# A change to a kernel

A Trainium2 kernel in raw Bass. Each change is traced through the code before it is run; then its result is given, and at the end why.

## The inputs

From the reference program:

~~~python
kernel_name = 'mk_flamingo_gated_d1_seqx_r8_ee8ec2'
~~~

The reference program's inputs, by name, type and shape:

~~~text
x: float32 [32, 128, 128]
ctx_1024: float32 [32, 128, 128]
g_xattn: float32 [1]
g_ffn: float32 [1]
L0_xattn_Wqkv: float32 [128, 384]
L0_xattn_bqkv: float32 [384]
L0_xattn_Wqkv_aux: float32 [128, 384]
L0_xattn_bqkv_aux: float32 [384]
L0_xattn_Wo: float32 [128, 128]
L0_xattn_bo: float32 [128]
L0_xattn_g: float32 [16]
L0_ffn_gate_w: float32 [64, 128]
L0_ffn_gate_bias: float32 [64]
L0_ffn_We_gate: float32 [64, 128, 64]
L0_ffn_We_up: float32 [64, 128, 64]
L0_ffn_We_down: float32 [64, 64, 128]
L0_ffn_Ws_gate: float32 [128, 64]
L0_ffn_Ws_up: float32 [128, 64]
L0_ffn_Ws_down: float32 [64, 128]
~~~

## The kernel

This version passes the check below. Parts that the changes do not touch are left out, as marked.

~~~python
from contextlib import ExitStack
import concourse.bass as bass
from concourse import mybir
F32 = mybir.dt.float32
F32R = mybir.dt.float32r
BF16 = mybir.dt.bfloat16
FP16 = mybir.dt.float16
ALU = mybir.AluOpType
ACT = mybir.ActivationFunctionType
AXX = mybir.AxisListType.X
P = 128
H, DH = 16, 8
PART = 3
Q_AT = (1, 2, 0)
K_AT = (1, 2, 0)
ROWS_S = 6 * DH
SHIFT = 60
# ... lines 18 to 29 stand in the diff
NG, TG, TK = 8, 4, 8
ROUTE_SCALE = 2.5
LOW, MARK, LOWER, HIGH = -3.0e38, -3.2e38, -3.4e38, 3.0e38
class Map:
    def __init__(self, nc, base, end):
        self.nc, self.at, self.end = nc, base, end
    def __call__(self, name, shape, dt):
        size = {F32: 4, F32R: 4, BF16: 2, FP16: 2}[dt]
        for n in shape[1:]:
            size *= n
        t = self.nc.alloc_sbuf_tensor_at(name, shape, dt, offset=self.at)
        self.at += (size + 31) // 32 * 32
        assert self.at <= self.end, (name, self.at, self.end)
        return t
def wait(eng, sem, value):
    if isinstance(value, int) and value <= 0:
        return
    eng.wait_ge(sem, value)
def wait_tick(nc, sem, value, tick):
    wait(nc.vector, sem, value)
    if not isinstance(value, int):
        nc.vector.tensor_copy(tick[0:1, 1:2], tick[0:1, 0:1])
def build(nc, x, ctx, g_xattn, g_ffn, Wqkv, bqkv, Wqkv_aux, bqkv_aux, Wo, bo, g_head,
          gate_w, gate_bias, We_gate, We_up, We_down, Ws_gate, Ws_up, Ws_down, out):
    NB = x.shape[0]
    CH = 2
    TC = CH * P
# ... lines 57 to 64 left out
    with ExitStack() as ctx_:
# ... lines 66 to 68 left out
        (b01, two_banks), (b23, wide), (rest_of_banks, _) = banks(0, 2), banks(2, 2), banks(4, 4)
        psum = b01 + b23 + rest_of_banks
        names = {}
        def sem(name):
            names[name] = ctx_.enter_context(nc.semaphore(name))
            return names[name]
# ... lines 75 to 85 left out
        NP = NEX // 2
# ... lines 87 to 101 left out
        cw_base = keep.at
# ... lines 103 to 126 left out
def attention(nc, sem, m, m_cw, psum, v):
    wide, two_banks = v["wide"], v["two_banks"]
# ... lines 129 to 136 left out
    NB, CH, TC = v["NB"], v["CH"], v["TC"]
    gw_in, gbias, xld, g_in, xl_in = v["gw_in"], v["gbias"], v["xld"], v["g_in"], v["xl_in"]
    NC = NB // CH
    BODY = 2 * CH
    LOOPS = NB // BODY
    NST = 3
    NX = 6
    HALF = P // 2
    HH = H // 2
# ... lines 146 to 148 left out
    for i in range(NST):
        base = m.at
        stack_q.append(m(f"stack_q{i}", [P, HH, CH, P], BF16))
        stack_k.append(m(f"stack_k{i}", [P, HH, CH, 2, P], BF16))
        if i == late % NST:
            m_late = Map(nc, base, m.at)
        if i == (late + 1) % NST:
            hhi_at = base
        if i == (late + 2) % NST:
            hlo_at = base
    kones = m("kones", [P, 4], BF16)
    x_at = m.at
    xin = [m(f"xin{i}", [P, CH, P], F32) for i in range(NX)]
    cin_at = m.at
    cin = [m(f"cin{i}", [P, CH, P], F32) for i in range(2)]
    stats = m("stats", [P, CH, 6], F32)
    mv = m("mv", [P, CH, 2], F32)
    var = m("var", [P, CH], F32)
    rstd = m("rstd", [P, CH], F32)
    eps = m("eps", [P, CH], F32)
    nshift = m("nshift", [P, CH], F32)
    mhalf = m("mhalf", [P, CH], F32)
    xn = m("xn", [P, CH, P], F32)
    xcT_at = m.at
    xcT = [m(f"xcT{i}", [P, 2, TC], F32) for i in range(2)]
    full_q = m_cw("full_q", [P, CH, P], F32)
    full_k = m_cw("full_k", [P, CH, 2, P], F32)
    parts_q = [m_cw(f"parts_q{i}", [P, PART, CH * P], BF16) for i in range(2)]
    parts_k = [m_cw(f"parts_k{i}", [P, PART, 2 * CH * P], BF16) for i in range(2)]
    rest = m("rest", [P, TC], F32)
# ... lines 179 to 184 stand in the diff
    osb = m("osb", [P, 4, P], F32)
    rden = m("rden", [P, H, 2], F32)
    att = m("att", [P, 2, H, DH], F32)
    attT = m("attT", [P, 2, P], F32)
    wob = attT
    wqkv = m("wqkv", [P, 3, P], F32)
    wqkva = m("wqkva", [P, 3, P], F32)
    wqk = m("wqk", [P, 3, P], F32)
    wo = m("wo", [P, 2, P], F32)
    ones = m("ones", [P, P], F32)
    zero = m("zero", [P, 1], F32)
    bcol = m("bcol", [P, 3], F32)
    bv = m("bv", [P, 2], F32)
    bo_row = m("bo_row", [P, P], F32)
    gc = m("gc", [P, 2], F32)
    ge = m("ge", [P, 2], F32)
    scale = float(DH) ** -0.5
    K = 4
    T = K * P
    EPG = E // NG
    f_xn = m_late("f_xn", [P, K, P], F32)
# ... lines 206 to 217 left out
    f_gtop = m("f_gtop", [P, K, 2, NG], F32)
    f_grest = m_late("f_grest", [P, K, NG], F32)
    f_best = m_late("f_best", [P, K, TK], F32)
    f_rep = m_late("f_rep", [P, K, E], F32)
    f_wsel, f_wnorm = f_masked, f_rep
    f_wT = m_late("f_wT", [NEX, T], F32)
    warm = m("warm", [P, 1], F32)
    s_bank, st_bank, o_bank, misc = psum[0:2], psum[2:4], psum[4:6], psum[6:8]
    GR = K * NG
    f_sig_p = s_bank[0][:, 0:K * E]
    f_sc_p = s_bank[0][:, K * E:K * E + 4 * GR].rearrange("p (g e) -> p g e", e=4)
    def spare(first, n):
        return s_bank[1][:, first * GR:(first + n) * GR].rearrange("p (g e) -> p g e", e=n)
    f_top_p, f_low_p, f_mid_b = spare(0, 2), spare(2, 2), spare(4, 2)
    f_tb_p, f_lb_p, f_top_c, f_mid_c, f_pen_p = (spare(6 + n, 1) for n in range(5))
    f_wsum_p = s_bank[1][:, 11 * GR:11 * GR + K]
    c_in, w_qkv_in, gate_in, wo_in = (sem(n) for n in ("biases_loaded", "wqkv_loaded", "gates_loaded", "wo_loaded"))
    ident_ok, ident_step = sem("ident_ready"), sem("ident_step")
    kones_ok, kones_rows = sem("ones_ready"), sem("kones_rows_ready")
    v_zero = sem("v_cleared")
    tanh_ok = sem("tanh_ready")
# ... lines 239 to 244 stand in the diff
    var_eps, shift_ok = sem("ln_var_eps"), sem("ln_shift")
    t_mm, t_ev = sem("transposes_done"), sem("xcT_ready")
    qk_mm, ka_mm, v_mm = sem("qk_projected"), sem("ka_projected"), sem("v_projected")
    q_ev, k_ev, ka_ev, v_ev = sem("q_copied"), sem("k_copied"), sem("ka_copied"), sem("v_ready")
    hi_ok, rest_ok, mid_ok, lo_ok = sem("parts_hi"), sem("parts_rest"), sem("parts_mid"), sem("parts_low")
    q_st = [sem(f"q_parts_stored{i}") for i in range(2)]
    k_st = [sem(f"k_parts_stored{i}") for i in range(2)]
    q_first, k_first = sem("first_q_parts_stored"), [sem(f"first_k_parts_stored{c}") for c in range(CH)]
    stk0 = [[sem(f"first_stack_half{a}_loaded{c}") for c in range(CH)] for a in range(2)]
    stk = [[sem(f"stack_half{a}_loaded{i}") for i in range(NST)] for a in range(2)]
    s_mm, mx_ok = sem("scores_for_max"), sem("max_taken")
    nm_neg, nm_hi, nm_ok, nm_mm, nm_ev = (sem(n) for n in (
        "max_negated", "nmax_hi", "nmax_ready", "nmax_transposed", "nmaxT_ready"))
    neg = misc[1][:, P:P + 4 * HH].rearrange("p (e h) -> p e h", h=HH)
    shift, shift_zero = sem("shift_rows_loaded"), sem("shift_rows_cleared")
    stack_clear = sem("stacks_cleared")
    st_mm, p_ok, pv_ok = sem("shifted_scores"), sem("p_ready"), sem("pv_done")
    o_ev, ot_mm, rd_ok, at_ok = sem("o_copied"), sem("o_transposed"), sem("rden_ready"), sem("att_ready")
    at_mm, at_ev, wo_mm = sem("att_transposed"), sem("attT_ready"), sem("wo_done")
    xb_ok, x2_ok = sem("xres_biased"), sem("x2_ready")
    x2_st = v["x2_st"]
# ... lines 266 to 276 left out
    q_v = q_d.rearrange("n s (d h) c t -> n (s d) (h c t)", d=DH)
    q0_v = q0_d.rearrange("c s (d h) t -> c (s d) (h t)", d=DH)
    k0_v = k0_d.rearrange("c s (d h) a t -> c (s d) (h a t)", d=DH)
    k_v = k_d.rearrange("n s (d h) c a t -> n (s d) (h c a t)", d=DH)
# ... lines 281 to 288 left out
                + [(n, c, r) for n in (LIGHT, LIGHT + 1) for c, r in ((0, 0), (1, 0), (1, 3))]
                + [(NC - 1, c, r) for c, r in ((0, 1), (0, 2), (0, 3), (1, 0), (1, 1))])
    assert len(SPLIT_AT) == NP
    ROUTE_AT = {(2, 1): (0, 1 / 4), (2, 3): (2 / 4, 3 / 4, 1), (2, 4): (2, 3), (2, 5): (4, 5), (2, 6): (6, 7),
                (2, 7): (8,), (3, 3): (9, 10), (3, 4): (11, 12), (3, 5): (13,)}
    STATS_AT = ((2, 7), (3, 3), (3, 5))
    def pair_raw(q):
        return w_raw[:, 0:3:2 if q == NP - 1 else 1, q, :]
    def pair_lo(q):
        return w_lo[:, 0:3:2 if q == NP - 1 else 1, q, :]
    def pair_hi(q):
        return w_hi[:, q, 0:3:2 if q == NP - 1 else 1, :]
    one = lambda a: a.rearrange("(a n) -> a n", a=1)
    col = lambda a: a.rearrange("(n a) -> n a", a=1)
    def q_of(n):
        own = stack_q[n % NST][:]
        return own if n else own.rearrange("p h c t -> p (h c t)").rearrange("p (c h t) -> p h c t", c=CH, h=HH)
    def k_of(n):
        own = stack_k[n % NST][:]
        return own if n else own.rearrange("p h c a t -> p (h c a t)").rearrange("p (c h a t) -> p h c a t", c=CH, h=HH, a=2)
    def weight_loads(sp):
# ... lines 310 to 318 stand in the diff
        bias = (v["bqkv"], v["bqkv_aux"])[a][2 * P:3 * P]
        eng.dma_start(bv[:, a:a + 1], col(bias), allow_slow_non_contiguous=True).then_inc(gate_in, 16)
        eng.dma_start(wo[:, a, :], v["Wo"]).then_inc(wo_in, 16)
    def on_sp(sp):
        def load_x(n):
            wait(sp, x2_ok, CH * (n - NX + 1))
            sp.dma_start(xin[n % NX][:], x_v[n]).then_inc(x_in[n % NX], 16)
            wait(sp, t_ev, n - 1)
            sp.dma_start(cin[n % 2][:], c_v[n]).then_inc(x_in[n % NX], 16)
        def store_q(n, i):
            wait(sp, lo_ok, SPLITS * n + 1)
            sp.dma_start(q_d[n].rearrange("s p c t -> p s (c t)"), parts_q[i][:]).then_inc(q_st[i], 16)
        def store_k(n, i):
            wait(sp, lo_ok, SPLITS * (n + 1))
            sp.dma_start(k_d[n].rearrange("s p c a t -> p s (c a t)"), parts_k[i][:]).then_inc(k_st[i], 16)
        def load_products(to, rows, keys, half, width, done):
            own = rows[:, half * width:(half + 1) * width]
            mixed = own if keys else own[DH:]
            step = DH if keys else 0
            sp.dma_start(to[0:4 * DH], bass.AP(mixed.tensor, mixed.offset,
                                               [[2 * width, 2 * DH], [step * 2 * width, 2], [1, width]])).then_inc(done, 16)
            plain = own[DH:3 * DH] if keys else own[0:2 * DH]
            sp.dma_start(to[4 * DH:6 * DH], plain).then_inc(done, 16)
        def load_stack_q(n):
            s = n % NST
            wait(sp, st_mm, UNITS * CH * (n - NST + 1))
            wait(sp, q_st[n % 2], 16 * ((n + 1) // 2))
            for half in (1, 0):
                load_products(stack_q[s][PARTS_AT[half]:PARTS_AT[half] + ROWS_S].rearrange("p h c t -> p (h c t)"),
                              q_v[n], False, half, HH * TC, stk[half][s])
        def load_stack_k(n):
            s = n % NST
            wait(sp, st_mm, UNITS * CH * (n - NST + 1))
            wait(sp, k_st[n % 2], 16 * ((n + 1) // 2))
            for half in (1, 0):
                load_products(stack_k[s][PARTS_AT[half]:PARTS_AT[half] + ROWS_S].rearrange("p h c a t -> p (h c a t)"),
                              k_v[n], True, half, 2 * HH * TC, stk[half][s])
# ... lines 356 to 364 left out
        def load_first(c):
            wait(sp, q_first, 32)
            for half in (1, 0):
                load_products(q_of(0)[PARTS_AT[half]:PARTS_AT[half] + ROWS_S, :, c].rearrange("p h t -> p (h t)"),
                              q0_v[c], False, half, HH * P, stk0[half][c])
            wait(sp, k_first[c], 16)
            for half in (1, 0):
                load_products(k_of(0)[PARTS_AT[half]:PARTS_AT[half] + ROWS_S, :, c].rearrange("p h a t -> p (h a t)"),
                              k0_v[c], True, half, 2 * HH * P, stk0[half][c])
# ... lines 374 to 386 left out
        def small_weights(j):
            if j == 0:
                sp.dma_start(gw_in[:], v["gate_w"]).then_inc(g_in, 16)
                sp.dma_start(gbias[:], one(v["gate_bias"]).to_broadcast([P, E])).then_inc(g_in, 16)
# ... lines 391 to 403 left out
        sp.dma_start(tg_f[:], one(v["g_ffn"]).to_broadcast([P, 1])).then_inc(gate_in, 16)
        sp.dma_start(bo_row[:], one(v["bo"]).to_broadcast([P, P])).then_inc(wo_in, 16)
# ... lines 406 to 419 left out
        def body(g, last):
            for j in range(2):
# ... lines 422 to 424 left out
                if not last:
                    if n == 0:
                        sp.wait_ge(stack_clear, NST)
# ... lines 428 to 469 left out
    def on_pool(pool):
# ... lines 471 to 476 left out
        pool.memset(mhalf[:], -0.5).then_inc(kones_ok, 1)
        pool.memset(ones[:], 1.0).then_inc(kones_ok, 1)
        pool.memset(zero[:], 0.0).then_inc(kones_ok, 1)
        pool.memset(eps[:], EPS).then_inc(kones_ok, 1)
        pool.wait_ge(kones_ok, 4)
# ... lines 482 to 494 left out
        def split(n, half, c):
            e, i = SPLITS * n + half * (c + 1), n % 2
            at = slice(0, TC) if half == 0 else slice(c * TC, (c + 1) * TC)
            src = (full_q[:].rearrange("p c t -> p (c t)"), full_k[:].rearrange("p c a t -> p (c a t)"))[half][:, at]
            hi, mid, low = ((parts_q, parts_k)[half][i][:, (Q_AT, K_AT)[half][s], at] for s in range(PART))
            unit = ones[:, 0:1].to_broadcast([P, TC])
# ... lines 501 to 521 left out
        def clear_shift(b):
            n, c = b // CH, b % CH
            wait(pool, st_mm, UNITS * (b + 1))
            none = zero[64:68, 0:1].unsqueeze(1).to_broadcast([4, HH, P // 2])
            pool.tensor_tensor(q_of(n)[64:68, :, c, :].bitcast(F32), none, none,
                               ALU.add).then_inc(shift_zero, 1)
            wait(pool, shift_zero, b + 1)
# ... lines 529 to 533 left out
        def clear_v(i):
            pool.memset(V[i][:], 0.0).then_inc(v_zero, 1)
            pool.wait_ge(v_zero, 3 * i + 1)
            pool.memset(V[i][:, 0, :, :, DH], 1.0).then_inc(v_zero, 1)
            pool.memset(V[i][:, 1, :, :, 2 * DH + 1], 1.0).then_inc(v_zero, 1)
# ... lines 539 to 548 left out
        for half in range(2):
# ... lines 550 to 552 left out
        for half in range(2):
# ... lines 554 to 571 left out
        def weights_done(n):
            return sum(at[0] <= n if n >= LIGHT else at[:2] <= (n, 0) for at in SPLIT_AT)
        def body(g, left):
            for j in range(2):
                n, b = 2 * g + j, BODY * g + CH * j
                if 0 < n and b - 1 + CH * NST < NB:
# ... lines 578 to 584 left out
                    pool.wait_ge(st_mm, UNITS * b)
                    pool.wait_ge(xb_ok, n + 1)
                    pool.memset(f_wT[E:NEX, :], 1.0).then_inc(fc_ok, 1)
                    pool.wait_ge(fc_ok, 3)
                if left == 1 and j == 1:
                    first_root()
                early = [q for q in range(weights_done(n - 1), weights_done(n)) if SPLIT_AT[q][0] < n]
                for q in early:
                    rest_of(q)
                if n + 4 < NC:
                    root_and_shift(n + 4)
                for q in range(weights_done(n - 1) + len(early), weights_done(n)):
                    rest_of(q)
                if n + 3 < NC:
                    splits(n + 3)
        for g in range(LOOPS - 2):
            body(g, 2)
        body(LOOPS - 2, 1)
        body(LOOPS - 1, 0)
    def on_act(act):
        gate_side(act, 0)
# ... lines 606 to 617 stand in the diff
        def clear_last_stack():
            act.wait_ge(kones_rows, 1)
            clear_stack_q(NST - 1)
            for a in range(2):
                one_col = kones[:, 2 * a:2 * a + 2].bitcast(F32).unsqueeze(1).unsqueeze(1).to_broadcast([P, HH, CH, P // 2])
                ins = act.activation(stack_k[NST - 1][:, :, :, a, :].bitcast(F32), one_col, ACT.Copy)
            ins.then_inc(stack_clear, 1)
        def gates():
            act.wait_ge(gate_in, 16 * 6)
            act.activation(ge[:], gc[:], ACT.Exp, scale=-1.0).then_inc(cstep_a, 1)
            act.activation(tg_x[:], tg_x[:], ACT.Tanh).then_inc(tanh_ok, 1)
            act.activation(tg_f[:], tg_f[:], ACT.Tanh).then_inc(tanh_ok, 1)
        def evac_t(n, i):
            wait(act, t_mm, n + 1)
            act.activation(xcT[i][:].rearrange("p a t -> p (a t)"), misc[1][:], ACT.Copy).then_inc(t_ev, 1)
        def copy_q(n):
            wait(act, qk_mm, n + 1)
            wait(act, lo_ok, SPLITS * (n - 1) + 1)
            act.activation(full_q[:], misc[0][:, 0:TC].rearrange("p (c t) -> p c t", c=CH),
                           ACT.Identity, bias=bcol[:, 0:1]).then_inc(q_ev, 1)
        def copy_k(n):
            wait(act, lo_ok, SPLITS * n)
            act.activation(full_k[:, :, 0, :], misc[0][:, TC:2 * TC].rearrange("p (c t) -> p c t", c=CH),
                           ACT.Identity, bias=bcol[:, 1:2]).then_inc(k_ev, 1)
        def copy_first_ka(n):
            wait(act, ka_mm, n + 1)
            act.activation(full_k[:, :, 1, :], misc[0][:, 0:TC].rearrange("p (c t) -> p c t", c=CH),
                           ACT.Identity, bias=bcol[:, 2:3]).then_inc(ka_ev, 1)
        def copy_v(n, i):
            wait(act, v_mm, n + 1)
            for a in range(2):
                c0 = a * (DH + 1)
                ins = act.activation(V[i][:, a, :, :, c0:c0 + DH],
                                     misc[0][:, a * TC:(a + 1) * TC].rearrange("p (c h d) -> p c h d", h=H, d=DH),
                                     ACT.Copy)
# ... lines 653 to 656 left out
        def exps(b, r):
            pair = ROUNDS * b + r
            wait(act, st_mm, 2 * (pair + 1))
            wait(act, pv_ok, 2 * (pair + 1 - RP))
            act.activation(prob[pair % RP][:].rearrange("p u k -> p (u k)"), wide[:], ACT.Exp,
# ... lines 662 to 669 left out
        def copy_o(b, par):
            wait(act, pv_ok, UNITS * (b + 1))
            wait(act, ot_mm, b)
            act.activation(osb[:].rearrange("p u q -> p (u q)"), o_bank[par][:], ACT.Copy).then_inc(o_ev, 1)
        def copy_att(b, par):
            wait(act, at_mm, b + 1)
            wait(act, wo_mm, b)
            act.activation(attT[:].rearrange("p a q -> p (a q)"), o_bank[par][:, 0:2 * P], ACT.Copy).then_inc(at_ev, 1)
        def high_of(q):
            act.activation(pair_hi(q), pair_raw(q), ACT.Copy).then_inc(cv_hi, 1)
        def first_gate():
            act.wait_ge(fg_mm, 1)
            act.activation(gwT[:], misc[0][:, 0:E], ACT.Copy).then_inc(fg_ev, 1)
        def first_norm(half):
            act.wait_ge(frs_ok, 2)
            for k in range(2 * half, 2 * half + 2):
                ins = act.activation(f_xn[:, k, :], xld[:, k, :], ACT.Identity, bias=f_shift[:, k:k + 1],
                                     scale=f_rstd[:, k:k + 1])
            ins.then_inc(fxn_ok, 1)
        def first_operand():
            act.wait_ge(fxt_mm, 1)
            act.activation(xhi[:], misc[0][:], ACT.Copy).then_inc(fhi_ok, 1)
        def first_xT():
            act.activation(f_xT[:], misc[0][:], ACT.Copy).then_inc(fxT_ok, 1)
        def first_exp():
            act.wait_ge(flg_mm, 1)
            act.activation(f_sig[:].rearrange("p k e -> p (k e)"), misc[1][:, 0:K * E], ACT.Exp,
                           scale=-1.0).then_inc(fe_ok, 1)
        def first_wT():
            act.wait_ge(fwt_mm, 1)
# ... lines 700 to 708 stand in the diff
        copy_first_ka(0)
        gates()
        copy_q(1)
        copy_k(1)
        copy_first_ka(1)
        act.wait_ge(v_zero, 3)
        copy_v(0, 0)
        evac_t(2, 0)
        clear_last_stack()
        copy_q(2)
        copy_k(2)
        shift_rows(0)
        def body(g, left):
            last, before_last = left == 0, left == 1
            for k in range(BODY):
                b, n, i, odd = BODY * g + k, 2 * g + k // CH, k // CH, k % CH
                first = b == 0
                more = not (last and i == 1)
                late = last or (before_last and k == BODY - 1)
                for r in range(ROUNDS):
                    exps(b, r)
# ... lines 730 to 777 left out
    def on_dve(dve):
# ... lines 779 to 787 left out
        def clear_stack(i):
            for a in range(2):
                one_col = kones[:, 2 * a:2 * a + 2].bitcast(F32).unsqueeze(1).to_broadcast([P, HH * CH, P // 2])
# ... lines 791 to 810 left out
            ins.then_inc(stats_ok, 1)
        def norm_mean(n):
            wait(dve, stats_ok, n + 1)
            wait(dve, xn_ok, n)
            for c in range(CH):
                ins = nc.vector.bn_aggr(mv[:, c, :], stats[:, c, :])
            ins.then_inc(mv_ok, 1)
        def norm_stats(n):
            norm_sums(n)
            norm_mean(n)
            wait(dve, mv_ok, n + 1)
            nc.vector.tensor_scalar(var[:], mv[:, :, 1], EPS, None, ALU.add).then_inc(var_ok, 1)
        def norm(n):
            wait(dve, rstd_ok, n + 1)
            wait(dve, t_mm, n)
            for c in range(CH):
                ins = nc.vector.tensor_scalar(xn[:, c, :], xin[n % NX][:, c, :], mv[:, c, 0:1], rstd[:, c:c + 1],
                                              ALU.subtract, ALU.mult)
            ins.then_inc(xn_ok, 1)
        def maxima(b, par, u):
# ... lines 831 to 846 stand in the diff
            wait(dve, nm_mm, b)
            wait(dve, t_ev, turned)
            nc.vector.tensor_scalar(neg, mx[par][:], -1.0, None, ALU.mult).then_inc(nm_neg, 1)
            wait(dve, nm_neg, b + 1)
            nc.vector.tensor_copy(nmax[:, 0:4, 0, :], neg).then_inc(nm_hi, 1)
            wait(dve, nm_hi, b + 1)
            nc.vector.tensor_tensor(nmax[:, 0:4, 1, :], neg, nmax[:, 0:4, 0, :], ALU.subtract).then_inc(nm_ok, 1)
        def evac_nmax(b):
            wait(dve, nm_mm, b + 1)
            wait(dve, shift, 16 * b)
            nc.vector.tensor_copy(nmaxT[:], misc[1][0:4 * H, 0:P // 2].bitcast(BF16)).then_inc(nm_ev, 1)
        def copy_ka(n):
            wait(dve, ka_mm, n + 1)
            nc.vector.tensor_scalar(full_k[:, :, 1, :], misc[0][:, 0:TC].rearrange("p (c t) -> p c t", c=CH),
                                    bcol[:, 2:3], None, ALU.add).then_inc(ka_ev, 1)
        def normalise(b, par):
            wait(dve, ot_mm, b + 1)
            wait(dve, at_mm, b)
            o = o_bank[par][:].rearrange("q (h e) -> q h e", e=VW)
            nc.vector.reciprocal(rden[:], o[:, :, DH:2 * DH + 2:DH + 1]).then_inc(rd_ok, 1)
            wait(dve, rd_ok, b + 1)
            nc.vector.tensor_tensor(
                att[:].rearrange("q a h d -> q h a d"),
                o[:, :, 0:2 * (DH + 1)].rearrange("q h (a e) -> q h a e", a=2)[:, :, :, 0:DH],
                rden[:].unsqueeze(3).to_broadcast([P, H, 2, DH]), ALU.mult).then_inc(at_ok, 1)
# ... lines 872 to 896 left out
        def first_route(part):
# ... lines 898 to 908 left out
            if part == 1:
# ... lines 910 to 914 left out
                for h, to in ((0, sp), (1, f_sc_s[:])):
                    tt(to.rearrange("p (k g) e -> p k g e", k=K), logit[:, :, :, h], bias[:, :, :, h],
# ... lines 917 to 992 left out
        def split(n, i, half, c):
            e = SPLITS * n + half * (c + 1)
            at = slice(0, TC) if half == 0 else slice(c * TC, (c + 1) * TC)
            src = (full_q[:].rearrange("p c t -> p (c t)"), full_k[:].rearrange("p c a t -> p (c a t)"))[half][:, at]
            rem = rest[:]
            hi, mid, low = ((parts_q, parts_k)[half][i][:, (Q_AT, K_AT)[half][s], at] for s in range(PART))
# ... lines 999 to 1023 left out
        for r in range(ROUNDS):
# ... lines 1025 to 1029 left out
        for r in range(ROUNDS):
# ... lines 1031 to 1034 left out
        def body(g, left):
            last = left == 0
            for k in range(BODY):
                b, n, i, odd = BODY * g + k, 2 * g + k // CH, k // CH, k % CH
                first = b == 0
                one_more, two_more = not (last and k == BODY - 1), not (last and k >= BODY - 2)
                late = last or (left == 1 and k == BODY - 1)
                for u in range(UNITS):
# ... lines 1043 to 1045 left out
                    if two_more:
# ... lines 1047 to 1049 left out
                    if u == 7 and two_more and b + 2 < NB - 1:
# ... lines 1051 to 1075 left out
    def on_pe(pe):
# ... lines 1077 to 1079 left out
            for c in range(CH):
                nc.tensor.transpose(misc[1][:, c * P:(c + 1) * P], xn[:, c, :], ident[:])
            for c in range(CH):
                ins = nc.tensor.transpose(misc[1][:, TC + c * P:TC + (c + 1) * P], cin[i][:, c, :], ident[:])
            ins.then_inc(t_mm, 1)
        def project_one(n, i, o):
            wait(pe, t_ev, n + 1)
            return nc.tensor.matmul(misc[0][:, o * TC:(o + 1) * TC], wqk[:, o, :], xcT[i][:, 0, :],
                                    start=True, stop=True)
        def project_qk(n, i):
            project_one(n, i, 0)
            project_one(n, i, 1).then_inc(qk_mm, 1)
        def project_ka(n, i):
            wait(pe, q_ev, n + 1)
            wait(pe, k_ev, n + 1)
            nc.tensor.matmul(misc[0][:, 0:TC], wqk[:, 2, :], xcT[i][:, 1, :],
                             start=True, stop=True).then_inc(ka_mm, 1)
        def project_v(n, i, a, parts=range(CH)):
            for c in parts:
                o = (a * CH + c) * P
                ins = nc.tensor.matmul(misc[0][:, o:o + P], xcT[i][:, a, c * P:(c + 1) * P],
# ... lines 1101 to 1115 stand in the diff
            ins = nc.tensor.matmul(s_bank[u % 2][:, j * TC:(j + 1) * TC], q_of(n)[at, h % HH, c, :],
                                   k_of(n)[at, h % HH, c].rearrange("p a t -> p (a t)"), start=True, stop=True)
            if j == 1:
                ins.then_inc(s_mm, 1)
# ... lines 1120 to 1130 stand in the diff
                                           start=True, stop=True)
            ins.then_inc(s_mm, 2)
        def shifted(b, u, j):
# ... lines 1134 to 1140 stand in the diff
                wait(pe, p_ok, ROUNDS * b + u // 2)
# ... lines 1142 to 1148 stand in the diff
            if u == 0:
                wait(pe, v_ev, n + 1)
                wait(pe, x2_ok, b - 1)
            if u % 2 == 0:
                wait(pe, p_ok, ROUNDS * b + u // 2 + 1)
            for j in range(HPU):
                ins = nc.tensor.matmul(o_bank[par][VW * j:VW * (j + 1), (u // 2) * P:(u // 2 + 1) * P],
                                       V[i][:, a, par, h0 + j, :], prob[(ROUNDS * b + u // 2) % RP][:, u % 2, j * P:(j + 1) * P],
                                       start=a == 0, stop=a == 1)
            ins.then_inc(pv_ok, 1)
        def turn_o(b, par):
            wait(pe, o_ev, b + 1)
            for r in range(4):
                ins = nc.tensor.transpose(o_bank[par][:, r * P:(r + 1) * P], osb[:, r, :], ident[:])
            ins.then_inc(ot_mm, 1)
        def turn_att(b, par):
            wait(pe, at_ok, b + 1)
            for a in range(2):
                ins = nc.tensor.transpose(o_bank[par][:, a * P:(a + 1) * P], att[:, a].rearrange("q h d -> q (h d)"),
                                          ident[:])
            ins.then_inc(at_mm, 1)
        def out_proj(b, par):
            wait(pe, at_ev, b + 1)
# ... lines 1172 to 1177 stand in the diff
                                nmax[:].rearrange("p e s h -> p (e s h)"), ident_bf[:]).then_inc(nm_mm, 1)
        def first_turn_gate():
            pe.wait_ge(g_in, 32)
            pe.wait_ge(v_ev, NC - 1)
            nc.tensor.transpose(misc[0][:, 0:E], gw_in[:], ident[0:E, 0:E]).then_inc(fg_mm, 1)
        def first_turn_x():
            pe.wait_ge(v_ev, NC)
            pe.wait_ge(fxn_ok, 2)
            for k in range(K):
                ins = nc.tensor.transpose(misc[0][:, k * P:(k + 1) * P], f_xn[:, k, :], ident[:])
            ins.then_inc(fxt_mm, 1)
        def first_logits():
            pe.wait_ge(fxT_ok, 1)
            wait(pe, nm_ev, NB - 1)
            for k in range(K):
                ins = nc.tensor.matmul(misc[1][:, k * E:(k + 1) * E], f_xT[:, k * P:(k + 1) * P], gwT[:],
                                       start=True, stop=True)
            ins.then_inc(flg_mm, 1)
        def first_turn_w():
            pe.wait_ge(flo_ok, 1)
            pe.wait_ge(frw_ok, 1)
            for k in range(K):
                ins = nc.tensor.transpose(misc[0][0:E, k * P:(k + 1) * P], f_wnorm[:, k, :], ident[:])
            ins.then_inc(fwt_mm, 1)
        def bias_of_v():
            pe.wait_ge(wo_ok, 4)
            pe.wait_ge(kones_ok, 4)
            for half in range(2):
                ins = nc.tensor.matmul(misc[1][:, 0:P], ones[:], wob[:, half, :], start=half == 0, stop=half == 1)
# ... lines 1207 to 1212 stand in the diff
        project_ka(0, 0)
        pe.wait_ge(ka_ev, 1)
        project_qk(1, 1)
        project_ka(1, 1)
        pe.wait_ge(ka_ev, 2)
        project_v(0, 0, 0)
        project_v(0, 0, 1)
        wait(pe, t_ev, 2)
        transposes(2, 0)
        first_scores(0, 0)
        first_scores(0, 1)
        pe.wait_ge(v_ev, 1)
        project_one(2, 0, 0)
        first_scores(0, 2)
        first_scores(0, 3)
        project_one(2, 0, 1).then_inc(qk_mm, 1)
        first_scores(1, 0)
        turn_max(0)
        first_scores(1, 1)
        project_ka(2, 0)
        first_scores(1, 2)
        first_scores(1, 3)
        def body(g, left):
            last, before_last = left == 0, left == 1
            for k in range(BODY):
                b, n, i, odd = BODY * g + k, 2 * g + k // CH, k // CH, k % CH
                first, second = b == 0, b < 2
                more = not (last and i == 1)
# ... lines 1241 to 1258 stand in the diff
                            pe.wait_ge(fe_ok, 1)
                        turn_max(b + 1)
                    if r == 1 and not first:
                        turn_o(b - 1, 1 - odd)
                    if r == 1 and first:
                        wait(pe, nm_ev, b + 2)
                        bias_of_v()
                    if r == 2 and not odd and n + 3 < NC:
                        wait(pe, nm_ev, b + 2)
                        if first:
                            pe.wait_ge(bo_ok, 1)
                        transposes(n + 3, 1 - i)
                    if r == 2 and odd and n + 3 < NC:
                        project_ka(n + 3, 1 - i)
                    if r == 2 and not first:
                        turn_att(b - 1, 1 - odd)
                    for u in (2 * r, 2 * r + 1):
                        if u >= LAG:
                            weighted(b, odd, u - LAG, n, i)
                        elif not first:
                            weighted(b - 1, 1 - odd, u + UNITS - LAG, n if odd else n - 1, i if odd else 1 - i)
# ... lines 1280 to 1319 left out
def experts(nc, sem, psum, v):
# ... lines 1321 to 1324 left out
    NEX, NP, NB = v["NEX"], v["NP"], v["NB"]
# ... lines 1326 to 1342 left out
    def room(at, size):
        return Map(nc, at, at + size)
# ... lines 1345 to 1385 left out
    EARLIER, P_STAT = 2, NP - 3
# ... lines 1387 to 1389 left out
    def on_sp(sp):
# ... lines 1391 to 1433 left out
        for half in range(2):
            at = slice(2 * half, 2 * half + 2)
            sp.wait_ge(last_done, half + 1)
            sp.dma_start(out_v[NCH - 1][:, at], osb[1][:, at]).then_inc(o_st[1], 16)
# ... lines 1438 to 1469 left out
    def on_act(act, copy_o, copy_att):
# ... lines 1471 to 1477 left out
        def operands(c, i):
            wait(act, xt_mm, c)
            wait(act, g_mm, NP * (c - 1))
            act.activation(xhi[i][:], misc[:], ACT.Copy).then_inc(xhi_ok, 1)
            wait(act, lg_mm, c - 1)
            act.activation(xT[:], misc[:], ACT.Copy).then_inc(xT_ok, 1)
# ... lines 1484 to 1489 left out
        def evac_w(c):
# ... lines 1491 to 1494 left out
            act.activation(wT[0:E, :], misc[0:E, :], ACT.Copy).then_inc(wt_ev, 1)
# ... lines 1496 to 1502 left out
        def hid_hi(n, k):
            at = slice(F if k % NP == NP - 1 else 0, P)
            wait(act, h_ok, n + 1)
            wait(act, dn_mm, n + 1 - RH)
            act.activation(hhi[k % RH][at], h_buf[k % RS][at], ACT.Copy).then_inc(hh_ok, 1)
        def copy_y(c, i):
            wait(act, dn_mm, NP * (c + 1))
            wait(act, yt_mm, c)
            act.activation(ysb[:], y_bank[i][:], ACT.Copy).then_inc(y_ev, 1)
        def body(g, last):
            for j in range(2):
# ... lines 1514 to 1516 left out
                ahead = 0 if first else EARLIER
                for q in range(NP):
# ... lines 1519 to 1528 left out
                    if more:
                        if q == P_NORM:
                            norm(c + 1)
                        if q == P_OPER - ahead:
                            operands(c + 1, 1 - j)
                        if q == P_SIG - ahead:
                            sigmoids(c + 1, 1 - j)
                        if q == P_WEV - ahead:
# ... lines 1537 to 1545 left out
        for half in range(2):
            at = slice(H2 * half, H2 * (half + 1))
            act.activation(ysb[:, at], y_bank[1][:, at], ACT.Copy).then_inc(last_copied, 1)
    def on_dve(dve, normalise, residual):
# ... lines 1550 to 1570 left out
        def route(c, i, part):
# ... lines 1572 to 1575 left out
            if part == 0:
# ... lines 1577 to 1579 left out
                for h, to in ((0, sp), (1, sc_s[:])):
                    tt(to.rearrange("p (k g) e -> p k g e", k=K), logit[:, :, :, h], bias[:, :, :, h],
# ... lines 1582 to 1659 left out
        def act_up(n, k, ups):
            at = slice(F if k % NP == NP - 1 else 0, P)
# ... lines 1662 to 1665 left out
            nc.vector.tensor_tensor(a_buf[k % RS][at], s_buf[k % RS][at], u_bank[k % 3][at], ALU.mult).then_inc(a_ok, 1)
# ... lines 1667 to 1681 left out
        def body(g, last):
            for j in range(2):
# ... lines 1684 to 1686 left out
                ahead = 0 if first else EARLIER
                for q in range(NP):
# ... lines 1689 to 1696 left out
                    if q == F_OUT - ahead and not first:
                        finish(c - 1, g - 1 + j, 1 - j)
                    if more:
                        if q == P_OPER - ahead:
                            oper_lo(c + 1, 1 - j)
                        if 0 <= q + ahead - P_ROUTE < ROUTE_PARTS:
                            route(c + 1, 1 - j, q + ahead - P_ROUTE)
# ... lines 1704 to 1715 left out
        for half in range(2):
            at = slice(H2 * half, H2 * (half + 1))
            dve.wait_ge(last_turned, half + 1)
            nc.vector.scalar_tensor_tensor(out=osb[1][:].rearrange("p k d -> p (k d)")[:, at], in0=last_bank[half][:, 0:H2],
                                           scalar=tg_f[:, 0:1], in1=x2c[:].rearrange("p k d -> p (k d)")[:, at],
                                           op0=ALU.mult, op1=ALU.add).then_inc(last_done, 1)
    def on_pe(pe, turn_o, turn_att, out_proj):
# ... lines 1723 to 1771 left out
        def body(g, last):
            for j in range(2):
# ... lines 1774 to 1776 left out
                ahead = 0 if first else EARLIER
                for q in range(NP):
                    n, k = NP * c + q, NP * j + q
                    if q == P_WT - ahead and more:
# ... lines 1781 to 1798 left out
                    if q == F_TURN - ahead and not first:
# ... lines 1800 to 1802 left out
                    if more:
                        if q == P_TURN - ahead:
                            wait(pe, wt_ev, c)
                            turn_x(c + 1)
                        if q == P_LOGIT - ahead:
                            logits(c + 1)
                        if q == P_WT - ahead:
# ... lines 1810 to 1818 left out
        for half in range(2):
# ... lines 1820 to 1829 left out
def kernel(**inputs):
# ... lines 1831 to 1840 left out
    for i, (shape, dtype) in enumerate(_OUTS):
# ... lines 1842 to 1845 left out
    got = tuple(r.results[0][f"out_{i}_dram"] for i in range(len(_OUTS)))
    return got[0]
~~~

## The check

Each version is built for the chip and then run in the instruction-level simulator with its race detector on. The run must end, and the outputs must be finite and agree with the reference within bounds. A version can fail by a data race, a semaphore race, a deadlock, NaN or inf, wrong values, a read of memory that it has not written, or a refusal by the build. The simulator fills memory that was never written with NaN and refuses most reads of bytes that still belong to an earlier tile. The race detector takes semaphore waits and drains, with what follows from them, as order. Queue order serves between TensorE's matmuls and transposes, except in the row-tile case below; on another engine it does not order a compute instruction's write after an earlier compute instruction's read, whatever the distance. It also counts as data races, when nothing orders them, two engines on one PSUM bank and 32-partition quadrant, reads included; two matmuls from different row tiles of one tiling mode into one bank and quadrant; and two Pool instructions in which different Q7 cores both read or both write the same 16 partitions, the cores being counted from each operand's start partition. A wait on an engine's compute instruction covers its earlier compute instructions. Most reads of SBUF or PSUM bytes last written under another tensor's name are refused, padding included.

## Change 1, to the kernel above

~~~diff
--- before.py
+++ after.py
@@ -18,12 +18,13 @@
 PARTS_AT = (0, 68)
 SCORE_ROWS = ((0, ROWS_S), (64, 68 + ROWS_S))
 SHIFTED_ROWS = ((0, 64), (64, 68 + ROWS_S))
-S_HEAD = (8, 10, 12, 14, 0, 2, 4, 6)
+S_ROW = (0, 8, 2, 10, 4, 12, 6, 14)
 VW = 32
 RP = 2
 LAG = 2
 EPS = 1e-5
 HPU = 4
+ROW_OF = tuple(h % 2 * (H // 2) + h // 2 for h in range(H))
 UNITS = 2 * H // HPU
 ROUNDS = UNITS // 2
 E, F = 64, 64
@@ -179,6 +180,7 @@
     mid_at = m.at
     V = [m(f"V{i}", [P, 2, CH, H, VW], F32) for i in range(2)]
     prob = [m(f"prob{i}", [P, 2, HPU * P], F32) for i in range(RP)]
+    brow, brow_in = (prob[0][0:1, k, 0:3 * P] for k in range(2))
     mx = [m(f"mx{i}", [P, 4, HH], F32) for i in range(2)]
     nmax = m("nmax", [P, 8, 2, HH], BF16)
     nmaxT = m("nmaxT", [4 * H, P], BF16)
@@ -239,6 +241,7 @@
     cstep_a, cstep_v = sem("const_step_act"), sem("const_step_dve")
     wo_ok, bo_mm, bo_ok = sem("wo_gated"), sem("bo_projected"), sem("bo_row_ready")
     wqk_ok = sem("wqk_reordered")
+    b_row, b_mm, b_ev = sem("biases_by_row"), sem("biases_turned"), sem("biases_ready")
     stack_zero = sem("stacks_ready")
     x_in = [sem(f"x_in{i}") for i in range(NX)]
     stats_ok, mv_ok, var_ok, rstd_ok, xn_ok = (sem(n) for n in ("ln_stats", "ln_mv", "ln_var", "ln_rstd", "xn_ready"))
@@ -310,9 +313,8 @@
         sp.dma_start(wqkv[:], v["Wqkv"].rearrange("d (o n) -> d o n", o=3)).then_inc(w_qkv_in, 16)
         sp.dma_start(wqkva[:], v["Wqkv_aux"].rearrange("d (o n) -> d o n", o=3)).then_inc(w_qkv_in, 16)
     def bias_loads(sp):
-        turned = lambda a: a.rearrange("(h d a) -> d h a", d=DH, a=1)
-        for i, b in enumerate((turned(v["bqkv"][0:P]), turned(v["bqkv"][P:2 * P]), turned(v["bqkv_aux"][P:2 * P]))):
-            sp.dma_start(bcol[:, i:i + 1], b, allow_slow_non_contiguous=True).then_inc(c_in, 16)
+        sp.dma_start(brow_in[:, 0:2 * P], one(v["bqkv"][0:2 * P])).then_inc(c_in, 16)
+        sp.dma_start(brow_in[:, 2 * P:3 * P], one(v["bqkv_aux"][P:2 * P])).then_inc(c_in, 16)
     def gate_side(eng, a):
         eng.dma_start(gc[:, a:a + 1], v["g_head"].rearrange("(h a b) -> h a b", a=1, b=1).to_broadcast([H, DH, 1])
                       ).then_inc(gate_in, 16)
@@ -606,12 +608,18 @@
         act.dma_start(tg_x[:], one(v["g_xattn"]).to_broadcast([P, 1])).then_inc(gate_in, 16)
         act.wait_ge(kones_ok, 4)
         act.activation(warm[:], zero[:], ACT.Exp).then_inc(warm_ok, 1)
-        by_width = lambda w: w.rearrange("p (h d) -> p d h", h=H)
-        out_by_width = lambda w: w.rearrange("p (d h) -> p d h", h=H)
+        def by_row(to, w):
+            act.activation(to.rearrange("p (d f i) -> p d f i", d=DH, f=2),
+                           w.rearrange("p (i f d) -> p d f i", d=DH, f=2), ACT.Copy).then_inc(wqk_ok, 1)
         act.wait_ge(w_qkv_in, 32)
-        act.activation(out_by_width(wqk[:, 0, :]), by_width(wqkv[:, 0, :]), ACT.Copy).then_inc(wqk_ok, 1)
-        act.activation(out_by_width(wqk[:, 1, :]), by_width(wqkv[:, 1, :]), ACT.Copy).then_inc(wqk_ok, 1)
-        act.activation(out_by_width(wqk[:, 2, :]), by_width(wqkva[:, 1, :]), ACT.Copy).then_inc(wqk_ok, 1)
+        by_row(wqk[:, 0, :], wqkv[:, 0, :])
+        by_row(wqk[:, 1, :], wqkv[:, 1, :])
+        by_row(wqk[:, 2, :], wqkva[:, 1, :])
+        act.wait_ge(c_in, 16 * 2)
+        for i in range(3):
+            act.activation(brow[:, i * P:(i + 1) * P].rearrange("a (d f i) -> a d f i", d=DH, f=2),
+                           brow_in[:, i * P:(i + 1) * P].rearrange("a (i f d) -> a d f i", d=DH, f=2),
+                           ACT.Copy).then_inc(b_row, 1)
         def clear_stack_q(i):
             return act.activation(stack_q[i][:].rearrange("p h c t -> p (h c t)").bitcast(F32),
                                   zero[:, 0:1].to_broadcast([P, HH * TC // 2]), ACT.Copy)
@@ -700,9 +708,11 @@
             act.wait_ge(fc_ok, 3)
             act.activation(f_wT[0:E, :], misc[0][0:E, :], ACT.Copy).then_inc(fwt_ev, 1)
         evac_t(0, 0)
+        act.wait_ge(b_mm, 1)
+        act.activation(bcol[:], st_bank[0][:, 0:3], ACT.Copy).then_inc(b_ev, 1)
         clear_stack_q(0).then_inc(stack_clear, 1)
         clear_stack_q(1).then_inc(stack_clear, 1)
-        act.wait_ge(c_in, 16 * 3)
+        act.wait_ge(b_ev, 1)
         copy_q(0)
         copy_k(0)
         evac_t(1, 1)
@@ -831,16 +841,16 @@
             wait(dve, s_mm, UNITS * b + u + 1)
             if u == 0:
                 wait(dve, nm_ok, b - 1)
-            f, h = S_HEAD[u] // HH, S_HEAD[u] % HH
+            f, h = S_ROW[u] // HH, S_ROW[u] % HH
             nc.vector.tensor_reduce(mx[par][:, 2 * f:2 * f + 2, h:h + 2].rearrange("p a h -> p h a"),
                                     s_bank[u % 2][:].rearrange("p (h a k) -> p h a k", h=2, a=2),
                                     AXX, ALU.max).then_inc(mx_ok, 1)
         def first_maxima(b, r):
             pair = ROUNDS * b + r
             wait(dve, s_mm, 2 * (pair + 1))
-            f, h = S_HEAD[2 * r] // HH, S_HEAD[2 * r] % HH
-            nc.vector.tensor_reduce(mx[b][:, 2 * f:2 * f + 2, h:h + 4].rearrange("p a h -> p h a"),
-                                    (wide, two_banks)[pair % 2][:].rearrange("p (h a k) -> p h a k", h=4, a=2),
+            h = S_ROW[2 * r]
+            nc.vector.tensor_reduce(mx[b][:, :, h:h + 2].rearrange("p (f a) h -> p f h a", f=2),
+                                    (wide, two_banks)[pair % 2][:].rearrange("p (f h a k) -> p f h a k", f=2, h=2, a=2),
                                     AXX, ALU.max).then_inc(mx_ok, 2)
         def minus_max(b, par, turned):
             wait(dve, mx_ok, UNITS * (b + 1))
@@ -1101,15 +1111,15 @@
                                        (wqkv, wqkva)[a][:, 2, :], start=True, stop=True)
             if a == 1:
                 ins.then_inc(v_mm, 1)
-        def stack_there(b, u):
+        def stack_there(b):
             n, c, s = b // CH, b % CH, b // CH % NST
             if c == 0:
-                wait(pe, stk[S_HEAD[u] // HH][s], 64 * ((n - 1) // NST + 1 if s else n // NST))
-            if u == 0:
-                wait(pe, shift_zero, CH if n == NST else b - CH * NST + 1)
+                for half in (1, 0):
+                    wait(pe, stk[half][s], 64 * ((n - 1) // NST + 1 if s else n // NST))
+            wait(pe, shift_zero, CH if n == NST else b - CH * NST + 1)
         def scores(b, u, j):
             n, c = b // CH, b % CH
-            h = S_HEAD[u] + j
+            h = S_ROW[u] + j
             if j == 0:
                 wait(pe, mx_ok, UNITS * b + u - 1)
             at = slice(*SCORE_ROWS[h // HH])
@@ -1120,11 +1130,12 @@
         def first_scores(b, r):
             pair = ROUNDS * b + r
             wait(pe, mx_ok, 2 * (pair - 1))
-            for u in (2 * r, 2 * r + 1):
-                for j in range(2):
-                    h = S_HEAD[u] + j
-                    if j == 0 and u in (0, 4):
-                        wait(pe, stk0[h // HH][b], 64)
+            if r == 0:
+                for half in (1, 0):
+                    wait(pe, stk0[half][b], 64)
+            for j in range(2):
+                for u in (2 * r, 2 * r + 1):
+                    h = S_ROW[u] + j
                     at = slice(*SCORE_ROWS[h // HH])
                     ins = nc.tensor.matmul((st_bank, s_bank)[pair % 2][u % 2][:, j * TC:(j + 1) * TC],
                                            q_of(0)[at, h % HH, b, :], k_of(0)[at, h % HH, b].rearrange("p a t -> p (a t)"),
@@ -1134,7 +1145,7 @@
             n, c = b // CH, b % CH
             if b == 0 and u == 0 and j == 0:
                 wait(pe, mx_ok, 2 * UNITS - 2)
-            a, h = u % 2, (u // 2) * HPU + j
+            a, h = u % 2, ROW_OF[(u // 2) * HPU + j]
             if u == 0 and j == 0:
                 wait(pe, shift, 16 * (b + 1))
             if j == 0 and u % 2 == 0:
@@ -1142,7 +1153,7 @@
             at = slice(*SHIFTED_ROWS[h // HH])
             ins = nc.tensor.matmul(st_bank[u % 2][:, j * P:(j + 1) * P], k_of(n)[at, h % HH, c, a, :],
                                    q_of(n)[at, h % HH, c, :], start=True, stop=True)
-            if j == HPU - 1:
+            if j == (HPU - 1, HPU - 2)[a]:
                 ins.then_inc(st_mm, 1)
         def weighted(b, par, u, n, i):
             a, h0 = u % 2, (u // 2) * HPU
@@ -1172,6 +1183,13 @@
             o = o_bank[par][:, 0:P]
             nc.tensor.matmul(o, attT[:, 0, :], wo[:, 0, :], start=True, stop=False)
             nc.tensor.matmul(o, attT[:, 1, :], wo[:, 1, :], start=False, stop=True).then_inc(wo_mm, 1)
+        def turn_biases():
+            pe.wait_ge(b_row, 3)
+            pe.wait_ge(kones_ok, 4)
+            for i in range(3):
+                ins = nc.tensor.matmul(st_bank[0][:, i:i + 1], brow[:, i * P:(i + 1) * P], ones[0:1, 0:1],
+                                       start=True, stop=True)
+            ins.then_inc(b_mm, 1)
         def turn_max(b):
             wait(pe, nm_ok, b + 1)
             nc.tensor.transpose(misc[1][:, 0:P // 2].bitcast(BF16),
@@ -1207,6 +1225,7 @@
             ins.then_inc(bo_mm, 1)
         pe.wait_ge(ident_ok, 1)
         transposes(0, 0)
+        turn_biases()
         pe.wait_ge(wqk_ok, 3)
         project_qk(0, 0)
         transposes(1, 1)
@@ -1241,18 +1260,27 @@
                 one_more, two_more = not (last and k == BODY - 1), not (last and k >= BODY - 2)
                 late = last or (before_last and k == BODY - 1)
                 for r in range(ROUNDS):
-                    if two_more and r % 2 == 0:
-                        stack_there(b + 2, 2 * r)
-                    for u in (2 * r, 2 * r + 1):
-                        ahead = (b + 2, u) if two_more else None
-                        shifted(b, u, 0)
-                        if ahead:
-                            scores(*ahead, 0)
-                        shifted(b, u, 1)
-                        shifted(b, u, 2)
-                        if ahead:
-                            scores(*ahead, 1)
-                        shifted(b, u, 3)
+                    if two_more and r == 0:
+                        stack_there(b + 2)
+                    u0, u1 = 2 * r, 2 * r + 1
+                    shifted(b, u0, 0)
+                    shifted(b, u1, 1)
+                    shifted(b, u0, 2)
+                    shifted(b, u1, 3)
+                    if two_more:
+                        scores(b + 2, u0, 0)
+                        scores(b + 2, u1, 0)
+                        shifted(b, u1, 0)
+                        shifted(b, u0, 1)
+                        shifted(b, u1, 2)
+                        shifted(b, u0, 3)
+                        scores(b + 2, u0, 1)
+                        scores(b + 2, u1, 1)
+                    else:
+                        shifted(b, u0, 1)
+                        shifted(b, u1, 0)
+                        shifted(b, u0, 3)
+                        shifted(b, u1, 2)
                     if r == 1 and late and one_more:
                         wait(pe, nm_ev, b + 1)
                         if b == NB - 2:
~~~

### Trace

1. The hunks, in order.
- `S_HEAD` becomes `S_ROW = (0, 8, 2, 10, 4, 12, 6, 14)`; `ROW_OF` maps head h to `h % 2 * 8 + h // 2`.
- `brow`, `brow_in` are views of `prob[0][0:1, k, 0:384]`, k = 0, 1.
- New semaphores `b_row`, `b_mm`, `b_ev`.
- `bias_loads`: two DMAs into `brow_in` on `c_in` replace three into `bcol`.
- ScalarE: `by_row` permutes `wqk`; three copies `brow_in` to `brow`.
- ScalarE copies `st_bank[0][:, 0:3]` to `bcol`; `c_in >= 48` becomes `b_ev >= 1`.
- `maxima` and `first_maxima` index `mx` through `S_ROW`.
- `stack_there` and `first_scores` wait on both halves; matmul order changes.
- `shifted` uses `ROW_OF`; `st_mm` rises at j = 3 (a = 0) or j = 2 (a = 1).
- `turn_biases`: three matmuls into `st_bank[0][:, 0:3]`, issued after `transposes(0, 0)`.
- The round body is reordered, with one order for `two_more` and another without.

2. Bias path. The two DMAs raise `c_in` to 32 and `act.wait_ge(c_in, 16 * 2)` asks for the full count. The copies read columns 512..895 of `prob[0]` partition 0 and write 0..383, all under the name `prob0`. `pe.wait_ge(b_row, 3)` precedes the matmuls (lhsT [1,128], rhs [1,1], output [128,1], fp32). `act.wait_ge(b_mm, 1)` precedes the PSUM read and `act.wait_ge(b_ev, 1)` precedes `copy_q(0)`. Can `first_scores(0, 0)` overwrite `st_bank[0]` early? `project_ka(0, 0)` waits on `q_ev >= 1`, a later ScalarE instruction, which covers the `bcol` copy. The first `exps` write of `prob[0]` waits on `st_mm >= 2`, later TensorE work than the reads of `brow`. Is there a row-tile conflict? `turn_biases` uses one contraction row in bank 2, and its next neighbour in that bank comes only after the `b_mm`, `q_ev` chain.

3. Permutation. Input column `(i f d)` is head h = 2i + f; output column `(d f i)` is d·16 + f·8 + i, so stack row f·8 + i = `ROW_OF[h]`. The bias copies use the same patterns. In `shifted`, slot j of round r holds `ROW_OF[4r + j]`, true head 4r + j, which `weighted` pairs with `V[..., h0 + j, :]`. `mx` is indexed by row, as are the stack rows. For `first_maxima`, r = 1: u = 2, 3 give rows 2+j and 10+j in banks 0 and 1 of the pair; the source `(f h a k)` and `mx[b][:, :, 2:4]` as `p f h a` agree. The values are consistent.

4. Row tiles. `SHIFTED_ROWS` gives partitions 0..63 for rows 0..7 and 64..115 for rows 8..15; `SCORE_ROWS` gives 0..47 and 64..115. All fit 64-row tiles, at positions 0 and 64: one tiling mode, two row tiles. In `shifted`, even j gives `ROW_OF` below 8 (tile 0), odd j gives 8 or more (tile 64). The bank is `st_bank[u % 2]`, with all 128 output partitions. So each bank now receives both row tiles within one round. Before the change a round's four heads shared one half. The Trainium skill, PSUM — Partial Sum Buffer, states that different row tiles cannot access one bank at the same time and that software must synchronise them; the check grants no queue order across row tiles.

5. Round body with `two_more`, b = 0, r = 0 (u0 = 0, u1 = 1):
- `shifted(0,0,0)`: bank 2, tile 0.
- `shifted(0,1,1)`: bank 3, tile 64.
- `shifted(0,0,2)`: bank 2, tile 0.
- `shifted(0,1,3)`: bank 3, tile 64.
- `scores(2,0,0)`: bank 0, tile 0, after `mx_ok >= 15`.
- `scores(2,1,0)`: bank 1, tile 64, after `mx_ok >= 16`.
- `shifted(0,1,0)`: bank 3, tile 0.
- `shifted(0,0,1)`: bank 2, tile 64.

Does anything order `shifted(0,1,0)` after `shifted(0,1,3)`? The `mx_ok` values come from `first_maxima`, which follow `first_scores` and know nothing of this round's `shifted` matmuls. `shifted(0,1,0)` has u = 1, so neither `u == 0 and j == 0` nor `j == 0 and u % 2 == 0` fires. None of the first four matmuls increments `st_mm`: (u0, 2) needs j = 3, (u1, 3) needs j = 2. No semaphore orders the pair. Two `scores` matmuls of 256 columns lie between them, one in each tile. Queue order within tile 64 puts `scores(2,1,0)` after `shifted(0,1,3)`, and within tile 0 puts `shifted(0,1,0)` after `scores(2,0,0)`, but no link crosses between the tiles. Whether the detector credits such spacing is not stated in the check.

6. Round body without `two_more` (b = NB−2 and NB−1). The order is (u0,0), (u1,1), (u0,2), (u1,3), (u0,1), (u1,0), (u0,3), (u1,2). `shifted(b,u0,2)` writes bank 2 from tile 0; the only matmul between it and `shifted(b,u0,1)`, which writes bank 2 from tile 64, is (u1,3) in tile 64. Nothing in tile 0 and no wait separates (u0,2) from (u0,1): with j = 1 both wait conditions are false. Likewise (u1,3), bank 3 from tile 64, is followed by (u1,0), bank 3 from tile 0, with one matmul between. These are two matmuls from different row tiles into one bank and all four quadrants, with no semaphore or drain: the conflict the check names.

7. `st_mm` counts. In both orders (u0,3) increments first and (u1,2) second, two per round, and (u1,2) is the last `shifted` matmul. `exps` waits for `2 * (pair + 1)`, and a wait on an engine's compute instruction covers its earlier compute instructions, so all eight writes precede the read of `wide`. `UNITS * (b + 1)` still counts 8 per block for `clear_shift` and the stack loads.

8. `s_mm` and `mx_ok`. `scores` increments at j = 1 in the order u0, u1, matching `UNITS * b + u + 1`. For b = 2, u = 1, `mx_ok >= 16` frees `s_bank[1]`. `maxima(2, 0)` reads bank 0 while TensorE writes bank 1. `s_bank[0]` always gets rows 0..7 and `s_bank[1]` rows 8..15, one tile per bank. In `first_scores` the same holds per bank. No cycle arises: `scores(b+2, u1, 0)` needs the maximum of u1 − 2, whose `s_mm` came a round earlier.

9. Stack waits. `stack_there` now waits for both halves at 64 per load (four DMAs of 16) at r = 0, earlier than before for half 0. Those loads depend on `st_mm` from chunk n − NST, already issued. The SP schedule lines are left out.

10. Weighing. Data paths, counts and the bias route close in steps 2, 3, 7 and 8. The remaining fault is in `st_bank`: both row tiles write each bank within a round with no semaphore between them. By the stated rule it is met at b = 0, r = 0 (step 5); if spacing by the `scores` pair were credited, the tail order of step 6 meets it with less separation. The forecast is a data race, a PSUM bank conflict across row tiles.

Verdict before the run: it fails with a data race (chance of passing: 22 in 100).

### Result

The version failed with a data race.

~~~text
PsumBankConflict: PSUM bank conflict (core 0): PE WRITE(bank2) and the earlier PE WRITE(bank2) both use PSUM bank 3, partitions 0-31, and nothing orders them: the earlier instruction is PE instruction #65 and engine PE is only synchronized with PE instructions through #61. PSUM collision: two Tensor Engine matmuls from different row tiles (stationary operands at SBUF partitions 64 and 0, tiling mode 64x128) write the same PSUM bank quadrant (partitions 0-127 and 0-127) without ordering. The PE array runs different row tiles of one tiling mode concurrently; on trn2 this is NRT error 1004 (PSUM_COLLISION) at 4 or more fp32 columns per matmul and silently wrong sums at 1-2 columns.
Prior Instruction I-8810 :  PE Matmult out=[dt.float32@bank2_set+896:[[1024, 128], [1, 128]]] in=[dt.bfloat16@stack_q0_67_set+131200:[[2048, 52], [1, 128]], dt.bfloat16@stack_k0_68_set+262528:[[4096, 52], [1, 128]]] start_tensor_calc=True stop_tensor_calc=True tile_size=(64, 128) tile_position=(64, 0) 
Current Instruction I-8815 :  PE Matmult out=[dt.float32@bank2_set+512:[[1024, 128], [1, 128]]] in=[dt.bfloat16@stack_q0_67_set:[[2048, 64], [1, 128]], dt.bfloat16@stack_k0_68_set+128:[[4096, 64], [1, 128]]] start_tensor_calc=True stop_tensor_calc=True tile_size=(64, 128) tile_position=(0, 0) 
~~~

## Trying a fix

Step 5 found it: I-8810 is `shifted(0,1,3)` (`bank2_set+896`, tile 64), I-8815 is `shifted(0,1,0)` (`+512`, tile 0), both bank 3. The bank must follow the row tile, `j % 2`; `weighted` must read the same slots of `prob`.

~~~diff
--- before.py
+++ after.py
@@ -1152,5 +1152,5 @@
                 wait(pe, p_ok, ROUNDS * b + u // 2)
             at = slice(*SHIFTED_ROWS[h // HH])
-            ins = nc.tensor.matmul(st_bank[u % 2][:, j * P:(j + 1) * P], k_of(n)[at, h % HH, c, a, :],
+            ins = nc.tensor.matmul(st_bank[j % 2][:, (2 * a + j // 2) * P:(2 * a + j // 2 + 1) * P], k_of(n)[at, h % HH, c, a, :],
                                    q_of(n)[at, h % HH, c, :], start=True, stop=True)
             if j == (HPU - 1, HPU - 2)[a]:
@@ -1165,5 +1165,5 @@
             for j in range(HPU):
                 ins = nc.tensor.matmul(o_bank[par][VW * j:VW * (j + 1), (u // 2) * P:(u // 2 + 1) * P],
-                                       V[i][:, a, par, h0 + j, :], prob[(ROUNDS * b + u // 2) % RP][:, u % 2, j * P:(j + 1) * P],
+                                       V[i][:, a, par, h0 + j, :], prob[(ROUNDS * b + u // 2) % RP][:, j % 2, (2 * a + j // 2) * P:(2 * a + j // 2 + 1) * P],
                                        start=a == 0, stop=a == 1)
             ins.then_inc(pv_ok, 1)
~~~

Even j now fills `st_bank[0]` from tile 0, odd j `st_bank[1]` from tile 64, in both round orders. Slots 2a + j // 2 cover four blocks per bank; `exps` copies them unchanged and `weighted` reads the same ones. Both `st_mm` increments still end the round, and `first_scores` already keeps this bank choice. The remaining risk is a left-out reader of `prob` or another fault hidden behind this one. Chance of passing: 85 in 100.

The patched version passed the check.

The run confirms that one row tile per `st_bank` bank, with `weighted` reading the matching slots of `prob`, passes in both round orders; the patched version was not run on a chip. The patch cures the fault: it adds no wait, and keeps the change's matmul order and its alternation of tiles. Only the placement of the blocks within `st_bank` and `prob` moves. No other printed place needs the same mend.

## Why change 1 failed

The rule that decides the case comes from the message and from the Trainium skill, "PSUM — Partial Sum Buffer": different row tiles writing one bank need software synchronisation. `st_bank[u % 2]` stood in the passing kernel too, where a round's four heads shared a half and `wait(pe, p_ok, ROUNDS * b + u // 2)` separated rounds.

The skill measured error 1004 for such collisions at 4 or more columns; these write 128. Whether this pair overlaps on a chip is not run.

The trace in hindsight. Step 5 decided it. Its doubt is settled: the two `scores` matmuls in between earn no order.

Step 7 is false in "In both orders (u0,3) increments first and (u1,2) second" and "(u1,2) is the last": with `two_more`, (u1,2) increments first and (u0,3) second and last. Two increments per round, the second on the last `shifted` matmul, still holds.

The tail conflict of step 6 was not reached; the patched version keeps that order but lacks the conflict, since each bank gets one tile. Step 9 rested in part on left-out SP lines.

To carry over. When a change remaps which SBUF partitions feed a matmul, moves its output to another bank or interleaves row tiles, list bank and row tile for each matmul in issue order, and check that a semaphore wait or a drain orders any two matmuls from different row tiles of one tiling mode that write the same bank and quadrant. Matmuls placed in between give no order by themselves.
